# Sharing the layer-0 expert masking products between the Vector and Pool engines, and rescheduling the softmax-weight steps

A Trainium2 kernel in raw Bass, reviewed for correctness before it was run.

## The reference

~~~python
import numpy as np
import jax
import jax.numpy as jnp
def _softmax(x, axis=-1):
    return jax.nn.softmax(x, axis=axis)
def _gelu(x):
    return jax.nn.gelu(x, approximate=True)
def _silu(x):
    return jax.nn.silu(x)
def _sigmoid(x):
    return jax.nn.sigmoid(x)
def _layernorm(x, axis=-1, eps=1e-05):
    m = jnp.mean(x, axis=axis, keepdims=True)
    v = jnp.var(x, axis=axis, keepdims=True)
    return (x - m) / jnp.sqrt(v + eps)
def _scatter_add(tgt, idx, src, axis=0):
    return tgt.at[idx].add(src)
def _segment_sum(src, seg, n):
    return jax.ops.segment_sum(src, seg, n)
kernel_name = 'mk_vit_tower_cls_d2_tok_img1024_r4_52c7d8'
def setup_inputs(seed: int=0):
    np.random.seed(seed)
    _w = jnp.asarray
    def _rec_inputs():
        import jax
        import jax.numpy as jnp
        _rk = jax.random.key(seed)
        x = -0.00016672 + 0.999947 * jax.random.normal(jax.random.fold_in(_rk, 1), (16, 3, 96, 96), jnp.float32)
        cls_tok = 0.02 * jax.random.normal(jax.random.fold_in(_rk, 5), (1, 1, 256), jnp.float32)
        return (x, cls_tok)
    x, cls_tok = _rec_inputs()
    def _L0_tok_setup():
        import jax, jax.numpy as jnp
        import numpy as np
        B, C, H, W = (64, 3, 96, 96)
        P = 16
        HP, WP = (H // P, W // P)
        N = HP * WP
        F = C * P * P
        D = 256
        key = jax.random.key(seed)
        k1, k2, k3, k4, k5 = jax.random.split(key, 5)
        data = jax.random.normal(k1, (B, C, H, W), dtype=jnp.float32)
        lim = 1.0 / np.sqrt(F)
        W_lin = jax.random.uniform(k2, (D, F), minval=-lim, maxval=lim, dtype=jnp.float32)
        b_lin = jax.random.uniform(k3, (D,), minval=-lim, maxval=lim, dtype=jnp.float32)
        class_token = jax.random.normal(k4, (1, 1, D), dtype=jnp.float32)
        position_embeddings = jax.random.normal(k5, (1, N + 1, D), dtype=jnp.float32)
        return {'data': data, 'W_lin': W_lin, 'b_lin': b_lin, 'class_token': class_token, 'position_embeddings': position_embeddings}
    _L0_tok_all = _L0_tok_setup()
    _L0_tok_in = {k: v for k, v in _L0_tok_all.items() if k in ('W_lin', 'b_lin', 'class_token', 'position_embeddings')}
    del _L0_tok_all
    def _L0_attn_setup():
        import jax, jax.numpy as jnp
        import numpy as np
        B, S, D_MODEL = (2, 512, 256)
        H, D = (16, 64)
        D_INNER = H * D
        EPS = 1e-05
        key = jax.random.key(seed)
        ks = jax.random.split(key, 10)
        sc = 0.02
        return {'x': jax.random.normal(ks[0], (B, S, D_MODEL), dtype=jnp.float32), 'Wq': jax.random.normal(ks[1], (D_MODEL, D_INNER), dtype=jnp.float32) * sc, 'Wk': jax.random.normal(ks[2], (D_MODEL, D_INNER), dtype=jnp.float32) * sc, 'Wv': jax.random.normal(ks[3], (D_MODEL, D_INNER), dtype=jnp.float32) * sc, 'Wg': jax.random.normal(ks[4], (D_MODEL, D_INNER), dtype=jnp.float32) * sc, 'Wa': jax.random.normal(ks[5], (D_MODEL, H), dtype=jnp.float32) * sc, 'ba': jax.random.normal(ks[6], (H,), dtype=jnp.float32) * sc, 'Wo': jax.random.normal(ks[7], (D_INNER, D_MODEL), dtype=jnp.float32) * sc, 'gn_w': jnp.ones((D_INNER,), dtype=jnp.float32), 'gn_b': jnp.zeros((D_INNER,), dtype=jnp.float32)}
    _L0_attn_all = _L0_attn_setup()
    _L0_attn_in = {k: v for k, v in _L0_attn_all.items() if k in ('Wq', 'Wk', 'Wv', 'Wg', 'Wa', 'ba', 'Wo', 'gn_w', 'gn_b')}
    del _L0_attn_all
    def _L0_ffn_setup():
        import jax, jax.numpy as jnp
        import numpy as np
        B, N, DIM = (2, 512, 256)
        HEADS, DIM_HEAD, EXPERTS = (8, 64, 8)
        SCALE = DIM_HEAD ** (-0.5)
        key = jax.random.key(seed)
        ks = jax.random.split(key, 6)
        dim_inner = HEADS * DIM_HEAD
        return {'x': jax.random.normal(ks[0], (B, N, DIM), jnp.float32), 'w_q': jax.random.normal(ks[1], (DIM, dim_inner), jnp.float32) * 0.02, 'w_k': jax.random.normal(ks[2], (DIM, dim_inner), jnp.float32) * 0.02, 'w_gate': jax.random.normal(ks[3], (DIM, HEADS * EXPERTS), jnp.float32) * 0.02, 'value_experts': jax.random.normal(ks[4], (EXPERTS, HEADS, DIM, DIM_HEAD), jnp.float32) * 0.02, 'output_experts': jax.random.normal(ks[5], (EXPERTS, HEADS, DIM_HEAD, DIM), jnp.float32) * 0.02}
    _L0_ffn_all = _L0_ffn_setup()
    _L0_ffn_in = {k: v for k, v in _L0_ffn_all.items() if k in ('w_q', 'w_k', 'w_gate', 'value_experts', 'output_experts')}
    del _L0_ffn_all
    def _L1_attn_setup():
        import jax, jax.numpy as jnp
        import numpy as np
        E = 256
        H = 16
        HD = E // H
        R = 8
        T, B = (512, 2)
        def _dora_linear(x, m, V, A, Bm, b):
            Vu = V + Bm @ A
            W = m / (jnp.linalg.norm(Vu) + 1e-08) * Vu
            return x @ W.T + b
        key = jax.random.key(seed)
        ks = jax.random.split(key, 16)
        query = jax.random.normal(ks[0], (T, B, E), dtype=jnp.float32)
        kk = jax.random.normal(ks[1], (T, B, E), dtype=jnp.float32)
        vv = jax.random.normal(ks[2], (T, B, E), dtype=jnp.float32)
        def make_dora(k1, k2, k3, k4):
            w = jax.random.normal(k1, (E, E), dtype=jnp.float32) * E ** (-0.5)
            m = jnp.linalg.norm(w)
            V = w / m
            A = jax.random.normal(k2, (R, E), dtype=jnp.float32) * E ** (-0.5)
            Bm = jax.random.normal(k3, (E, R), dtype=jnp.float32) * 0.01
            b = jax.random.normal(k4, (E,), dtype=jnp.float32) * 0.01
            return (m, V, A, Bm, b)
        mag_q, dir_q, A_q, B_q, bias_q = make_dora(ks[3], ks[4], ks[5], ks[6])
        mag_v, dir_v, A_v, B_v, bias_v = make_dora(ks[7], ks[8], ks[9], ks[10])
        k_w = jax.random.normal(ks[11], (E, E), dtype=jnp.float32) * E ** (-0.5)
        k_b = jax.random.normal(ks[12], (E,), dtype=jnp.float32) * 0.01
        out_w = jax.random.normal(ks[13], (E, E), dtype=jnp.float32) * E ** (-0.5)
        out_b = jax.random.normal(ks[14], (E,), dtype=jnp.float32) * 0.01
        return dict(query=query, key=kk, value=vv, mag_q=mag_q, dir_q=dir_q, A_q=A_q, B_q=B_q, bias_q=bias_q, mag_v=mag_v, dir_v=dir_v, A_v=A_v, B_v=B_v, bias_v=bias_v, k_w=k_w, k_b=k_b, out_w=out_w, out_b=out_b)
    _L1_attn_all = _L1_attn_setup()
    _L1_attn_in = {k: v for k, v in _L1_attn_all.items() if k in ('key', 'value', 'mag_q', 'dir_q', 'A_q', 'B_q', 'bias_q', 'mag_v', 'dir_v', 'A_v', 'B_v', 'bias_v', 'k_w', 'k_b', 'out_w', 'out_b')}
    del _L1_attn_all
    def _L1_ffn_setup():
        import jax, jax.numpy as jnp
        import numpy as np
        N_EXPERT_CAPACITY = 2
        key = jax.random.key(seed)
        k1, k2, k3, k4 = jax.random.split(key, 4)
        B, S, D, E, F = (8, 256, 256, 8, 512)
        x = jax.random.normal(k1, (B, S, D), dtype=jnp.float32)
        choice_w = jax.random.uniform(k2, (E, D), dtype=jnp.float32, minval=-1.0, maxval=1.0) * (1.0 / np.sqrt(D))
        w1 = jax.random.uniform(k3, (E, D, F), dtype=jnp.float32, minval=-1.0, maxval=1.0) * (1.0 / np.sqrt(D))
        w2 = jax.random.uniform(k4, (E, F, D), dtype=jnp.float32, minval=-1.0, maxval=1.0) * (1.0 / np.sqrt(F))
        return {'x': x, 'choice_w': choice_w, 'w1': w1, 'w2': w2}
    _L1_ffn_all = _L1_ffn_setup()
    _L1_ffn_in = {k: v for k, v in _L1_ffn_all.items() if k in ('choice_w', 'w1', 'w2')}
    del _L1_ffn_all
    return {'x': x, 'cls_tok': cls_tok, 'L0_tok_W_lin': _L0_tok_in['W_lin'], 'L0_tok_b_lin': _L0_tok_in['b_lin'], 'L0_tok_class_token': _L0_tok_in['class_token'], 'L0_tok_position_embeddings': _L0_tok_in['position_embeddings'], 'L0_attn_Wq': _L0_attn_in['Wq'], 'L0_attn_Wk': _L0_attn_in['Wk'], 'L0_attn_Wv': _L0_attn_in['Wv'], 'L0_attn_Wg': _L0_attn_in['Wg'], 'L0_attn_Wa': _L0_attn_in['Wa'], 'L0_attn_ba': _L0_attn_in['ba'], 'L0_attn_Wo': _L0_attn_in['Wo'], 'L0_attn_gn_w': _L0_attn_in['gn_w'], 'L0_attn_gn_b': _L0_attn_in['gn_b'], 'L0_ffn_w_q': _L0_ffn_in['w_q'], 'L0_ffn_w_k': _L0_ffn_in['w_k'], 'L0_ffn_w_gate': _L0_ffn_in['w_gate'], 'L0_ffn_value_experts': _L0_ffn_in['value_experts'], 'L0_ffn_output_experts': _L0_ffn_in['output_experts'], 'L1_attn_key': _L1_attn_in['key'], 'L1_attn_value': _L1_attn_in['value'], 'L1_attn_mag_q': _L1_attn_in['mag_q'], 'L1_attn_dir_q': _L1_attn_in['dir_q'], 'L1_attn_A_q': _L1_attn_in['A_q'], 'L1_attn_B_q': _L1_attn_in['B_q'], 'L1_attn_bias_q': _L1_attn_in['bias_q'], 'L1_attn_mag_v': _L1_attn_in['mag_v'], 'L1_attn_dir_v': _L1_attn_in['dir_v'], 'L1_attn_A_v': _L1_attn_in['A_v'], 'L1_attn_B_v': _L1_attn_in['B_v'], 'L1_attn_bias_v': _L1_attn_in['bias_v'], 'L1_attn_k_w': _L1_attn_in['k_w'], 'L1_attn_k_b': _L1_attn_in['k_b'], 'L1_attn_out_w': _L1_attn_in['out_w'], 'L1_attn_out_b': _L1_attn_in['out_b'], 'L1_ffn_choice_w': _L1_ffn_in['choice_w'], 'L1_ffn_w1': _L1_ffn_in['w1'], 'L1_ffn_w2': _L1_ffn_in['w2']}
def reference(x, cls_tok, L0_tok_W_lin, L0_tok_b_lin, L0_tok_class_token, L0_tok_position_embeddings, L0_attn_Wq, L0_attn_Wk, L0_attn_Wv, L0_attn_Wg, L0_attn_Wa, L0_attn_ba, L0_attn_Wo, L0_attn_gn_w, L0_attn_gn_b, L0_ffn_w_q, L0_ffn_w_k, L0_ffn_w_gate, L0_ffn_value_experts, L0_ffn_output_experts, L1_attn_key, L1_attn_value, L1_attn_mag_q, L1_attn_dir_q, L1_attn_A_q, L1_attn_B_q, L1_attn_bias_q, L1_attn_mag_v, L1_attn_dir_v, L1_attn_A_v, L1_attn_B_v, L1_attn_bias_v, L1_attn_k_w, L1_attn_k_b, L1_attn_out_w, L1_attn_out_b, L1_ffn_choice_w, L1_ffn_w1, L1_ffn_w2):
    import jax
    import jax.numpy as jnp
    def _L0_tok_ref(data, W_lin, b_lin, class_token, position_embeddings):
        import jax, jax.numpy as jnp
        import numpy as np
        B, C, H, W = (64, 3, 96, 96)
        P = 16
        HP, WP = (H // P, W // P)
        N = HP * WP
        F = C * P * P
        D = 256
        b = data.shape[0]
        x = data.reshape(b, C, HP, P, WP, P)
        x = x.transpose(0, 2, 4, 1, 3, 5).reshape(b, N, F)
        x = jnp.einsum('bnf,df->bnd', x, W_lin) + b_lin
        cls = jnp.broadcast_to(class_token, (b, 1, D))
        out = jnp.concatenate([cls, x], axis=1) + position_embeddings
        return out
    def _L0_attn_ref(x, Wq, Wk, Wv, Wg, Wa, ba, Wo, gn_w, gn_b):
        import jax, jax.numpy as jnp
        import numpy as np
        B, S, D_MODEL = (2, 512, 256)
        H, D = (16, 64)
        D_INNER = H * D
        EPS = 1e-05
        b, s, _ = x.shape
        q = jax.nn.silu(jnp.einsum('bsm,md->bsd', x, Wq).reshape(b, s, H, D).transpose(0, 2, 1, 3))
        k = jax.nn.silu(jnp.einsum('bsm,md->bsd', x, Wk).reshape(b, s, H, D).transpose(0, 2, 1, 3))
        v = jnp.einsum('bsm,md->bsd', x, Wv).reshape(b, s, H, D).transpose(0, 2, 1, 3)
        log_alpha = -jax.nn.softplus(jnp.einsum('bsm,mh->bsh', x, Wa) + ba)
        cum = jnp.cumsum(log_alpha, axis=1).transpose(0, 2, 1)
        diff = cum[:, :, :, None] - cum[:, :, None, :]
        causal = jnp.tril(jnp.ones((s, s), dtype=bool))
        decay = jnp.exp(jnp.where(causal, diff, -jnp.inf))
        attn = jnp.einsum('bhid,bhjd->bhij', q, k) * decay
        o = jnp.einsum('bhij,bhjd->bhid', attn, v)
        o = o.transpose(0, 2, 1, 3)
        mean = jnp.mean(o, axis=(1, 3), keepdims=True)
        var = jnp.var(o, axis=(1, 3), keepdims=True)
        o = (o - mean) / jnp.sqrt(var + EPS)
        o = o * gn_w.reshape(H, D) + gn_b.reshape(H, D)
        o = o.reshape(b, s, H * D)
        gate = jax.nn.sigmoid(jnp.einsum('bsm,md->bsd', x, Wg))
        return jnp.einsum('bsd,dm->bsm', o * gate, Wo)
    def _L0_ffn_ref(x, w_q, w_k, w_gate, value_experts, output_experts):
        import jax, jax.numpy as jnp
        import numpy as np
        B, N, DIM = (2, 512, 256)
        HEADS, DIM_HEAD, EXPERTS = (8, 64, 8)
        SCALE = DIM_HEAD ** (-0.5)
        b, n, _ = x.shape
        q = (x @ w_q).reshape(b, n, HEADS, DIM_HEAD).transpose(0, 2, 1, 3)
        k = (x @ w_k).reshape(b, n, HEADS, DIM_HEAD).transpose(0, 2, 1, 3)
        gates = jax.nn.sigmoid((x @ w_gate).reshape(b, n, HEADS, EXPERTS).transpose(0, 2, 1, 3))
        sel = jnp.argmax(gates, axis=-1)
        gm = jax.nn.one_hot(sel, EXPERTS, dtype=x.dtype) * gates
        values = jnp.einsum('bhne,ehdk,bnd->bhnk', gm, value_experts, x)
        sim = jnp.einsum('bhid,bhjd->bhij', q * SCALE, k)
        causal_mask = jnp.triu(jnp.ones((n, n), dtype=bool), 1)
        sim = jnp.where(causal_mask, jnp.finfo(sim.dtype).min, sim)
        attn = jax.nn.softmax(sim, axis=-1)
        out = jnp.einsum('bhij,bhjk->bhik', attn, values)
        out = jnp.einsum('bhne,ehkd,bhnk->bhnd', gm, output_experts, out)
        return out.sum(axis=1)
    def _L1_attn_ref(query, key, value, mag_q, dir_q, A_q, B_q, bias_q, mag_v, dir_v, A_v, B_v, bias_v, k_w, k_b, out_w, out_b):
        import jax, jax.numpy as jnp
        import numpy as np
        E = 256
        H = 16
        HD = E // H
        R = 8
        T, B = (512, 2)
        def _dora_linear(x, m, V, A, Bm, b):
            Vu = V + Bm @ A
            W = m / (jnp.linalg.norm(Vu) + 1e-08) * Vu
            return x @ W.T + b
        Tq, Bq, _ = query.shape
        q = _dora_linear(query, mag_q, dir_q, A_q, B_q, bias_q)
        k = query @ k_w.T + k_b
        v = _dora_linear(query, mag_v, dir_v, A_v, B_v, bias_v)
        q = q.reshape(Tq, Bq * H, HD).transpose(1, 0, 2)
        k = k.reshape(Tq, Bq * H, HD).transpose(1, 0, 2)
        v = v.reshape(Tq, Bq * H, HD).transpose(1, 0, 2)
        scale = HD ** (-0.5)
        attn = jnp.einsum('nqd,nkd->nqk', q, k) * scale
        attn = jax.nn.softmax(attn, axis=-1)
        out = jnp.einsum('nqk,nkd->nqd', attn, v)
        out = out.transpose(1, 0, 2).reshape(Tq, Bq, E)
        out = out @ out_w.T + out_b
        return out
    def _L1_ffn_ref(x, choice_w, w1, w2):
        import jax, jax.numpy as jnp
        import numpy as np
        N_EXPERT_CAPACITY = 2
        B, S, D = x.shape
        E = choice_w.shape[0]
        k = S * N_EXPERT_CAPACITY // E
        probs = jax.nn.softmax(jnp.einsum('bsd,ed->bse', x, choice_w), axis=-1)
        G, I = jax.lax.top_k(jnp.swapaxes(probs, -1, -2), k)
        x_in = jnp.take_along_axis(x[:, None, :, :], I[..., None], axis=2)
        h = jax.nn.silu(jnp.einsum('bekd,edf->bekf', x_in, w1))
        x_mlp = jnp.einsum('bekf,efd->bekd', h, w2)
        b_idx = jnp.arange(B)[:, None, None]
        out = jnp.zeros_like(x).at[b_idx, I].add(G[..., None] * x_mlp)
        return out
    h = _L0_tok_ref(x, L0_tok_W_lin, L0_tok_b_lin, L0_tok_class_token, L0_tok_position_embeddings)
    h = jnp.concatenate([jnp.broadcast_to(cls_tok, (h.shape[0], 1, h.shape[2])), h], axis=1)
    h = h + _L0_attn_ref(_layernorm(h, axis=-1), L0_attn_Wq, L0_attn_Wk, L0_attn_Wv, L0_attn_Wg, L0_attn_Wa, L0_attn_ba, L0_attn_Wo, L0_attn_gn_w, L0_attn_gn_b)
    h = h + _L0_ffn_ref(_layernorm(h, axis=-1), L0_ffn_w_q, L0_ffn_w_k, L0_ffn_w_gate, L0_ffn_value_experts, L0_ffn_output_experts)
    h = h + _L1_attn_ref(_layernorm(h, axis=-1), L1_attn_key, L1_attn_value, L1_attn_mag_q, L1_attn_dir_q, L1_attn_A_q, L1_attn_B_q, L1_attn_bias_q, L1_attn_mag_v, L1_attn_dir_v, L1_attn_A_v, L1_attn_B_v, L1_attn_bias_v, L1_attn_k_w, L1_attn_k_b, L1_attn_out_w, L1_attn_out_b)
    h = h + _L1_ffn_ref(_layernorm(h, axis=-1), L1_ffn_choice_w, L1_ffn_w1, L1_ffn_w2)
    return h
_drawn_inputs = setup_inputs
def setup_inputs(seed=0):
    import zlib
    import numpy as np
    out = dict(_drawn_inputs(seed))
    spreads = {'L0_attn_gn_w': (1.0, 0.2), 'L0_attn_gn_b': (0.0, 0.1)}
    factors = {'L0_attn_ba': 32.49,
     'L0_ffn_w_q': 8.0,
     'L0_ffn_w_k': 8.0,
     'L1_attn_bias_q': 64.0,
     'L1_attn_bias_v': 8.0,
     'L1_attn_k_b': 64.0,
     'L1_attn_out_b': 8.0}
    for name, (base, spread) in spreads.items():
        noise = np.random.default_rng([zlib.crc32(name.encode()), seed]).standard_normal(out[name].shape)
        drawn = base * np.exp(spread * noise) if base else spread * noise
        out[name] = jnp.asarray(drawn.astype(out[name].dtype))
    for name, factor in factors.items():
        out[name] = (out[name] * factor).astype(out[name].dtype)
    return out
~~~

## The kernel before

This version passed the check below.

Parts that the change does not touch are left out, as marked.

~~~python
from contextlib import ExitStack
import numpy as np
import concourse.bass as bass
from concourse import mybir
F32 = mybir.dt.float32
F32R = mybir.dt.float32r
BF16 = mybir.dt.bfloat16
I32 = mybir.dt.int32
ALU = mybir.AluOpType
ACT = mybir.ActivationFunctionType
AXX = mybir.AxisListType.X
B, S, D = 16, 38, 256
T = B * S
HB, HT = B // 2, T // 2
NP = 36
KC = D // 128
FC0 = 6
GMAX = 114
H0, C0 = 16, 8
H1, E0, C1 = 8, 8, 4
H2, HD2 = 16, 16
SG = ((0, 128), (128, 128), (256, 128), (384, 128), (512, 96))
E3, F3, CAP = 8, 512, S * 2 // 8
GRP = ((0, 114), (114, 114), (304, 114), (418, 114), (228, 76), (532, 76))
RING = 4
RAW, SPLIT, PIECE = 3, 5, 1024
NX = 20300
NACT = 4 * T
EPS = 1e-5
VEC = dict(b_lin=(0, 2), cls=(2, 2), class_tok=(4, 2), bias_q=(6, 2), k_b=(8, 2), out_b=(10, 2),
           gn_w=(12, 8), gn_b=(20, 8), mag_q=(28, 1), mag_v=(29, 1), even=(30, 1), odd=(31, 1))
NVEC = 32
CST = dict(ident=(0, 128), mean=(128, 128), ones=(256, 128), gn_block=(384, 128), after=(512, 128),
           neg_upto=(640, 128), pos_of=(768, S), image_of=(806, 6 * B), iota=(902, CAP), desc=(911, E0),
           position=(919, S))
NCST = 957
CSB = dict(ident=(0, 128), causal_t=(128, 4 * GMAX), causal_t2=(584, 4 * 76), causal=(888, 4 * GMAX),
           causal2=(1344, 4 * 76), same_pos=(1648, 512), select=(2160, 4096))
NCSB = 6256
def psum_order():
# ... lines 41 to 91 left out
    values1(0, 0)
    for c in range(C1):
        values1(c, 1)
        for i in range(3):
            add("act", "pt1", c, i)
        if c + 1 < C1:
            scores1(c + 1)
        for hf in halves:
            add("act", "pv1", c, hf)
        for e in range(E0):
            for hf in halves:
                add("act", "sel", c, e, hf)
            if e == 1 and c + 1 < C1:
                values1(c + 1, 0)
    norm(2)
# ... lines 107 to 146 left out
PSUM_TILES = psum_order()
TILE_NO = {name: i for i, (name, _) in enumerate(PSUM_TILES)}
READ_NO = {}
# ... lines 150 to 153 left out
def pieces():
# ... lines 155 to 159 left out
    out += [(("qk1", 0), 2 * KC * 128), (("val", 0, 0), KC * 4 * 128)]
    for c in range(C1):
        out.append((("val", c, 1), KC * 4 * 128))
        if c + 1 < C1:
            out += [(("qk1", c + 1), 2 * KC * 128), (("val", c + 1, 0), KC * 4 * 128)]
        out += [(("oexp", c, eq), 4 * D) for eq in range(2)]
    return out
PIECES = pieces()
PIECE_NO = {name: n for n, (name, _) in enumerate(PIECES)}
FIRST_AT = [sum(w for _, w in PIECES[:n]) for n in range(len(PIECES) + 1)]
# ... lines 170 to 172 left out
def build(nc, io):
    with ExitStack() as ctx:
        def sem(name):
            return ctx.enter_context(nc.semaphore(name))
        def sb(name, shape, dt=F32):
            return ctx.enter_context(nc.sbuf_tensor(name, shape, dt))
# ... lines 179 to 184 left out
        w_lo = sb("w_lo", [128, SPLIT, PIECE], F32R)
        act_hi = sb("act_hi", [128, NACT], F32R)
        act_lo = sb("act_lo", [128, NACT], F32R)
        cst = sb("cst", [128, NCST])
        csb_bits = sb("csb", [128, NCSB], mybir.dt.uint16)
# ... lines 190 to 259 left out
        vals = [cut(6 * 128, "p (g n) -> p g n", g=6) for _ in range(2)]
        gout, gout_hi, gout_lo = cut(T), cut(T), cut(T)
        gate, onehot, ohwork = (cut(6 * 64, "p (g n) -> p g n", g=6) for _ in range(3))
        gmax, ohmax = (cut(48, "p (g n) -> p g n", g=6) for _ in range(2))
        negmax1, sum1 = cut(32), [cut(16) for _ in range(2)]
        onehot_t = cut(T // 2, dt=BF16)
        chosen = [cut(T) for _ in range(3)]
        cut = Cut(region_x)
        q2, keven, kodd, o2t = (cut(KC * T, "p (k n) -> p k n", k=KC) for _ in range(4))
# ... lines 269 to 298 left out
        ring = [ctx.enter_context(nc.psum_tensor(f"ring{i}", [128, 512], F32)) for i in range(RING)]
        acc = [[ctx.enter_context(nc.psum_tensor(f"acc{i}{hf}", [128, 512], F32)) for hf in range(2)]
# ... lines 301 to 322 left out
        la_ln_done = sem("la_ln_done")
        la_done = sem("la_done")
        tanh_done = sem("tanh_done")
        steps_done = sem("steps_done")
        gsq_done = sem("gsq_done")
        gsq_read = sem("gsq_read")
        gvar_done = sem("gvar_done")
        gscale_done = sem("gscale_done")
        gn_scaled = sem("gn_scaled")
        gn_shifted = sem("gn_shifted")
        gn_gated = sem("gn_gated")
        og_hi_done = sem("og_hi_done")
        og_lo_done = sem("og_lo_done")
        wo_mms = sem("wo_mms")
        wo_added = sem("wo_added")
        onehot_done = sem("onehot_done")
        exp1_done = sem("exp1_done")
        scale1_done = sem("scale1_done")
        prob1_done = sem("prob1_done")
        vals_done = sem("vals_done")
        gout_split = sem("gout_split")
        masked_hi = sem("masked_hi")
        masked_lo = sem("masked_lo")
        expert_mms = sem("expert_mms")
        experts_added = sem("experts_added")
        dora_done = sem("dora_done")
        dora_sq = sem("dora_sq")
        fro_done = sem("fro_done")
        exp2_done = sem("exp2_done")
        prob2t_done = sem("prob2t_done")
        exp3_done = sem("exp3_done")
        shifted3 = sem("shifted3")
        probs_done = sem("probs_done")
        spread_done = sem("spread_done")
        rank_done = sem("rank_done")
        pick_done = sem("pick_done")
        pickw_done = sem("pickw_done")
        stored = sem("stored")
        gout_hi_done = sem("gout_hi_done")
        before_set = sem("before_set")
        def filled(*name):
            return TILE_NO[name] + 1
        def evacuated(*name):
            return READ_NO[name][1]
        def bank(*name):
            return ring[TILE_NO[name] % RING]
        def last_use(n):
# ... lines 370 to 373 left out
            if kind == "oexp":
                return expert_mms, E0 * i + 4 * name[2] + 4
            last = {"v0": ("v0", i, 5), "qk1": ("k1", i, 1),
                    "val": ("val", *name[1:], 5)}[kind]
# ... lines 378 to 386 left out
        def _(sp):
# ... lines 388 to 401 left out
            for m in range(2 * E3):
                if m == 0:
                    sp.wait_ge(wo_added, 2)
                elif 3 <= m < 6:
                    sp.wait_ge(lo_done, max(n for n in range(len(PIECES)) if n % RAW == m - 3) + 1)
                elif m >= 6:
                    last = ("y", (m - 6) // 2) if m % 2 else ("hid", (m - 6) // 2, 1)
                    sp.wait_ge(tiles_filled, filled(*last))
# ... lines 410 to 417 left out
        def _(pe):
# ... lines 419 to 431 left out
            def norm(n):
                pe.wait_ge(loaded["cst"], 16)
                for hf in range(2):
                    if n == 0:
                        pe.wait_ge(tok_added, 1)
                        pe.wait_ge(dve_evac, evacuated("tok", hf, KC - 1))
                    elif n == 1:
                        pe.wait_ge(wo_added, hf + 1)
                    elif n == 2:
                        pe.wait_ge(experts_added, hf + 1)
                    else:
# ... lines 443 to 497 left out
            def wo(c):
# ... lines 499 to 501 left out
                for mc in range(KC):
                    for hf in range(2):
                        last = three(acc[mc][hf][:, 0:HT], w, (act_hi, act_lo),
                                     (slice(None), slice(768 + 128 * mc, 896 + 128 * mc)),
                                     (slice(None), slice(o + hf * HT, o + (hf + 1) * HT)), c == 0, c == C0 - 1)
# ... lines 507 to 589 left out
                for hf in range(2):
                    project2(("q1", c, hf), w, 0)
                for hf in range(2):
                    project2(("k1", c, hf), w, 256)
                pe.wait_ge(act_evac, evacuated("k1", c, 1))
                for i in range(4):
                    par, small = i % 2, i // 2
                    groups = GRP[4:] if small else GRP[:4]
                    r = groups[0][1]
                    n = len(groups) * r
                    neg = constb("causal2" if small else "causal")
                    p = open_tile("score1", c, i)
                    mm(p[0:r, 0:n], constb("ident")[0:r, 0:r], neg[0:r, 0:n], start=True, stop=True)
                    for x, (t0, r) in enumerate(groups):
                        last = mm(p[0:r, x * r:(x + 1) * r], q1[c % 2][64 * par:64 * par + 64, t0:t0 + r],
                                  k1[c % 2][64 * par:64 * par + 64, t0:t0 + r], start=False, stop=True,
                                  skip_group_check=True)
                    last.then_inc(tiles_filled, 1)
            def through_expert(c, e):
                w = piece("oexp", c, e // 4)
                i = E0 * c + e
                pe.wait_ge(masked_hi, i + 1)
                pe.wait_ge(masked_lo, i + 1)
                o = 608 * (i % 4)
                for mc in range(KC):
                    at = D * (e % 4) + 128 * mc
                    for hf in range(2):
                        last = three(acc[mc][hf][:, 0:HT], w, (act_hi, act_lo), (slice(None), slice(at, at + 128)),
                                     (slice(None), slice(o + hf * HT, o + (hf + 1) * HT)),
                                     i == 0, i == E0 * C1 - 1)
                last.then_inc(expert_mms, 1)
            def values1(c, eq):
                w = piece("val", c, eq)
                for gi, (t0, r) in enumerate(GRP):
                    p = open_tile("val", c, eq, gi)
                    for kc in range(KC):
                        last = three(p[0:r, :], hn2, w, (slice(None), kc, slice(t0, t0 + r)),
                                     (slice(None), slice(512 * kc, 512 * kc + 512)), kc == 0, kc == KC - 1)
                    last.then_inc(tiles_filled, 1)
            scores1(0)
            pe.wait_ge(onehot_done, 1)
            for hf in range(2):
                p = open_tile("onehot_t", hf)
                for gi, (t0, r) in enumerate(GRP):
# ... lines 634 to 637 left out
            values1(0, 0)
            for c in range(C1):
                values1(c, 1)
                pe.wait_ge(prob1_done, 4 * c + 4)
                for i in range(3):
# ... lines 643 to 647 left out
                    last.then_inc(tiles_filled, 1)
                if c + 1 < C1:
                    scores1(c + 1)
                pe.wait_ge(vals_done, c + 1)
# ... lines 652 to 664 left out
                pe.wait_ge(act_evac, evacuated("onehot_t", 1))
                for e in range(E0 + 2):
                    if e == 2:
                        if c + 1 < C1:
                            values1(c + 1, 0)
                        if c == 0:
                            pe.wait_ge(wo_added, 2)
                    if e >= 2:
                        through_expert(c, e - 2)
                    if e < E0:
                        sel = constb("select")[0:64, (e * C1 + c) * 128:(e * C1 + c + 1) * 128]
                        for hf in range(2):
                            p = open_tile("sel", c, e, hf)
                            mm(p[:, 0:HT], sel, onehot_t[0:64, hf * HT:(hf + 1) * HT],
                               start=True, stop=True).then_inc(tiles_filled, 1)
            norm(2)
# ... lines 681 to 829 left out
        def _(act):
            stepped = [0]
            A = nc.scalar.activation
# ... lines 833 to 882 left out
            for c in range(C0 + 2):
# ... lines 884 to 916 left out
                if c >= 2:
# ... lines 918 to 921 left out
                    o = 608 * (l % 4)
                    A(act_hi[:, o:o + T], osb[l % 2], ACT.Copy).then_inc(og_hi_done, 1)
            act.wait_ge(dve_evac, evacuated("dora", 1, 1))
            for w in range(2):
# ... lines 926 to 948 left out
            for hf in range(2):
                act.wait_ge(tiles_filled, filled("onehot_t", hf))
                A(onehot_t[0:64, hf * HT:(hf + 1) * HT], bank("onehot_t", hf)[0:64, 0:HT],
                  ACT.Copy).then_inc(act_evac, 1)
            split(15)
            for c in range(C1):
                for i in range(3):
                    r = GMAX if i < 2 else 76
                    if c:
                        act.wait_ge(tiles_filled, filled("pv1", c - 1, 1))
                    act.wait_ge(tiles_filled, filled("pt1", c, i))
                    A(prob1t[i][0:r, :], bank("pt1", c, i)[0:r, 0:4 * r], ACT.Copy).then_inc(act_evac, 1)
                if c + 1 < C1:
                    scores1(c + 1)
                for hf in range(2):
                    if c:
                        act.wait_ge(gout_split, c)
                    act.wait_ge(tiles_filled, filled("pv1", c, hf))
                    A(gout[:, hf * HT:(hf + 1) * HT], bank("pv1", c, hf)[:, 0:HT], ACT.Copy).then_inc(act_evac, 1)
                act.wait_ge(act_evac, evacuated("pv1", c, 1))
                if c:
                    act.wait_ge(masked_hi, E0 * c)
                A(gout_hi.bitcast(F32R), gout, ACT.Copy).then_inc(gout_hi_done, 1)
                for e in range(E0):
                    i = E0 * c + e
                    if i >= 3:
                        act.wait_ge(masked_hi, i - 2)
                        act.wait_ge(masked_lo, i - 2)
                    for hf in range(2):
                        act.wait_ge(tiles_filled, filled("sel", c, e, hf))
                        A(chosen[i % 3][:, hf * HT:(hf + 1) * HT], bank("sel", c, e, hf)[:, 0:HT],
                          ACT.Copy).then_inc(act_evac, 1)
                    for n in SPLITS1[c].get(e, ()):
                        split(n)
            norm(2)
            act.wait_ge(dora_done, 1)
            for hf in range(2):
                t0 = hf * HT
                for mc in range(KC):
                    act.wait_ge(tiles_filled, filled("q2", hf, mc))
                    p = bank("q2", hf, mc)
                    A(q2[:, mc, t0:t0 + HT], p[:, 0:HT], ACT.Identity, bias=col("bias_q", mc),
                      scale=fro[:, 8:9]).then_inc(act_evac, 1)
                    act.wait_ge(tiles_filled, filled("k2", hf, mc))
                    p = bank("k2", hf, mc)
                    A(keven[:, mc, t0:t0 + HT], p[:, 0:HT], ACT.Identity, bias=kb_even_odd[:, 0, mc:mc + 1],
                      scale=col("even"))
                    A(kodd[:, mc, t0:t0 + HT], p[:, 0:HT], ACT.Identity, bias=kb_even_odd[:, 1, mc:mc + 1],
                      scale=col("odd")).then_inc(act_evac, 1)
# ... lines 998 to 1035 left out
        def _(dve):
            V = nc.vector
# ... lines 1038 to 1042 left out
            def norm(n, position_major=False):
# ... lines 1044 to 1052 left out
                for hf in range(2):
                    dve.wait_ge(rstd_done, 2 * n + hf + 1)
                    dve.wait_ge(dve_evac, evacuated("mean", n, hf))
                    if position_major:
                        for kc in range(KC):
                            o = hn[:, kc, :].rearrange("p (s b) -> p b s", b=B)[:, hf * HB:(hf + 1) * HB, :]
                            last = V.tensor_tensor(o, images(hc[:, hf, kc]), images(rstd[:, hf]), ALU.mult)
                    else:
                        last = V.tensor_tensor(hn[:, :, hf * HT:(hf + 1) * HT], hc[:, hf],
                                               rstd[:, hf].unsqueeze(1).to_broadcast([128, KC, HT]), ALU.mult)
                    last.then_inc(normed, 1)
            dve.wait_ge(loaded["vec"], 16)
# ... lines 1065 to 1091 left out
            split_norm(0)
            V.tensor_scalar(kb_even_odd[:, 0, :], cols("k_b"), col("even"), None, ALU.mult)
            V.tensor_scalar(kb_even_odd[:, 1, :], cols("k_b"), col("odd"), None, ALU.mult)
            V.tensor_scalar(half_b[:, :], cols("gn_b"), 0.5, None, ALU.mult)
            dve.wait_ge(loaded["rows"], 16)
            dve.wait_ge(tiles_filled, filled("la"))
# ... lines 1098 to 1104 left out
            for r, a, b in both:
                last = V.scalar_tensor_tensor(la_abs[0:r, a:b, :], la[0:r, a:b, :], -1.0, la[0:r, a:b, :],
                                              ALU.mult, ALU.max)
            last.then_inc(la_abs_done, 1)
            def v_tiles(quad):
# ... lines 1110 to 1117 left out
            for c in range(C0 + 2):
                if c < C0:
                    if c % 4 == 0:
                        v_tiles(c // 4)
                    for i in range(4):
# ... lines 1123 to 1125 left out
                        V.scalar_tensor_tensor(dst[:, hf * HT:(hf + 1) * HT], tanh_qk[i], 1.0,
                                               bank(name, c, hf)[:, 0:HT], ALU.add, ALU.mult).then_inc(dve_evac, 1)
                if c >= 2:
                    l = c - 2
                    dve.wait_ge(gscale_done, l + 1)
                    o = osb[l % 2].rearrange("p (b s) -> p b s", s=S)
                    V.tensor_tensor(o, o, gscale[l % 2].unsqueeze(2).to_broadcast([128, B, S]),
                                    ALU.mult).then_inc(gn_scaled, 1)
                if 1 <= c <= C0:
                    l = c - 1
# ... lines 1136 to 1142 left out
                if c < C0:
                    for i in range(4):
# ... lines 1145 to 1150 left out
                        V.scalar_tensor_tensor(part1(att, i), bank("score0", c, i)[0:r, 0:n], 0.25,
                                               part1(decay, i), ALU.mult, ALU.mult).then_inc(dve_evac, 1)
                if c >= 2:
                    l = c - 2
# ... lines 1155 to 1157 left out
                    V.scalar_tensor_tensor(osb[l % 2], tanh_g[l % 3], 1.0, osb[l % 2], ALU.add,
                                           ALU.mult).then_inc(gn_gated, 1)
                if 1 <= c <= C0:
                    l = c - 1
# ... lines 1162 to 1165 left out
                    dve.wait_ge(dve_evac, evacuated("gn", l))
                    settle(V.tensor_tensor(gvar, gmean[:, 0:16], gmean[:, 0:16], ALU.mult))
                    settle(V.tensor_tensor(gvar, gmean[:, 16:32], gvar, ALU.subtract))
                    V.tensor_scalar(gvar, gvar, 0.0, EPS, ALU.max, ALU.add).then_inc(gvar_done, 1)
                if c >= 2:
# ... lines 1171 to 1173 left out
                    dve.wait_ge(gn_gated, l + 1)
                    V.tensor_tensor(act_lo[:, o:o + T], osb[l % 2], act_hi[:, o:o + T].bitcast(F32),
                                    ALU.subtract).then_inc(og_lo_done, 1)
            for w in range(2):
# ... lines 1178 to 1198 left out
            for r, a, b in both:
                n = b - a
                eight = lambda t: t[0:r, a:b, :].rearrange("p g (h e) -> p (g h) e", e=E0)
                flat = lambda t: t[0:r, a:b, :].rearrange("p g n -> p (g n)")
                settle(V.tensor_reduce(flat(gmax), eight(gate), AXX, ALU.max))
                settle(V.tensor_tensor(eight(ohwork), eight(gate),
                                       flat(gmax).unsqueeze(2).to_broadcast([r, 8 * n, E0]), ALU.is_equal))
                settle(V.tensor_tensor(eight(ohwork), eight(ohwork),
                                       const("desc")[0:r, :].unsqueeze(1).to_broadcast([r, 8 * n, E0]), ALU.mult))
                settle(V.tensor_reduce(flat(ohmax), eight(ohwork), AXX, ALU.max))
                last = V.tensor_tensor(eight(onehot), eight(ohwork),
                                       flat(ohmax).unsqueeze(2).to_broadcast([r, 8 * n, E0]), ALU.is_equal)
            last.then_inc(onehot_done, 1)
            dve.wait_ge(onehot_done, 1)
            def scores1(c):
                for i in range(4):
                    r, n = (GMAX, 4) if i < 2 else (76, 2)
                    dve.wait_ge(tiles_filled, filled("score1", c, i))
                    p3 = bank("score1", c, i)[0:r, 0:n * r].rearrange("p (x j) -> p x j", x=n)
                    nm = negmax1[0:r, 4 * i:4 * i + n]
                    if c:
                        dve.wait_ge(dve_evac, evacuated("score1", c - 1, i))
                    settle(V.tensor_reduce(nm, p3, AXX, ALU.max, negate=True))
                    V.tensor_tensor(part1(prob1[c % 2], i).rearrange("p (x j) -> p x j", x=n), p3,
                                    nm.unsqueeze(2).to_broadcast([r, n, r]), ALU.add).then_inc(dve_evac, 1)
                for i in range(4):
                    r, n = (GMAX, 4) if i < 2 else (76, 2)
                    g0_, g1_ = (0, 4) if i < 2 else (4, 6)
                    dve.wait_ge(exp1_done, 4 * c + i + 1)
                    sm = sum1[c % 2][0:r, 4 * i:4 * i + n]
                    settle(V.tensor_reduce(sm, part1(prob1[c % 2], i).rearrange("p (x j) -> p x j", x=n),
                                           AXX, ALU.add))
                    settle(V.reciprocal(sm, sm))
                    V.tensor_tensor(sm, sm, gmax[0:r, g0_:g1_, 2 * c + i % 2], ALU.mult).then_inc(scale1_done, 1)
            def values1(c, eq):
                for gi, (_, r) in enumerate(GRP):
                    dve.wait_ge(tiles_filled, filled("val", c, eq, gi))
                    p = bank("val", c, eq, gi)
                    out = vals[c % 2][0:r, gi, :]
                    for e in range(4):
                        data = p[0:r, 128 * e:128 * e + 128]
                        if eq == 0 and e == 0:
                            settle(V.tensor_copy(out, data))
                            continue
                        pick8 = onehot[0:r, gi, E0 * 2 * c + 4 * eq + e:E0 * (2 * c + 2):E0]
                        if e == 0:
                            dve.wait_ge(dve_evac, evacuated("val", c, 0, gi))
                        last = V.copy_predicated(out.rearrange("p (h k) -> p h k", h=2),
                                                 pick8.bitcast(I32).unsqueeze(2).to_broadcast([r, 2, 64]),
                                                 data.rearrange("p (h k) -> p h k", h=2))
                        if e < 3:
                            settle(last)
                    last.then_inc(dve_evac, 1)
            scores1(0)
            values1(0, 0)
            for c in range(C1):
                values1(c, 1)
                if c + 1 < C1:
                    scores1(c + 1)
                dve.wait_ge(gout_hi_done, c + 1)
                if c:
                    dve.wait_ge(masked_lo, E0 * c)
                V.tensor_tensor(gout_lo, gout, gout_hi, ALU.subtract).then_inc(gout_split, 1)
                for e in range(E0):
                    i = E0 * c + e
                    if e == 2 and c + 1 < C1:
                        values1(c + 1, 0)
                    if i >= 4:
                        dve.wait_ge(expert_mms, i - 3)
                    o = T * (i % 4)
                    dve.wait_ge(act_evac, evacuated("sel", c, e, 1))
                    V.tensor_tensor(act_hi[:, o:o + T], gout_hi, chosen[i % 3], ALU.mult).then_inc(masked_hi, 1)
            dve.wait_ge(expert_mms, E0 * C1)
            for hf in range(2):
                for mc in range(KC):
                    hh = h[:, mc, hf * HT:(hf + 1) * HT]
                    last = V.tensor_tensor(hh, hh, acc[mc][hf][:, 0:HT], ALU.add)
                last.then_inc(experts_added, 1)
            dve.wait_ge(experts_added, 2)
            norm(2, position_major=True)
            dve.wait_ge(dora_done, 1)
            dve.wait_ge(tiles_filled, filled("q2", 0, 0))
            V.memset(v2[:, :, :, 16:17], 1.0)
            for sg, (t0, r) in enumerate(SG):
                dve.wait_ge(tiles_filled, filled("v2", sg))
                p = bank("v2", sg)
                V.scalar_tensor_tensor(v2[0:r, sg, :, 0:16], p[0:r, 0:D].rearrange("p (h n) -> p h n", h=H2),
                                       fro[0:r, 9:10], rows[0:r, 16:16 + D].rearrange("p (h n) -> p h n", h=H2),
                                       ALU.mult, ALU.add).then_inc(dve_evac, 1)
            for part in range(2):
                rows2, n = (128, 512) if part == 0 else (96, 128)
                for j in range(4):
                    dve.wait_ge(tiles_filled, filled("score2", j, part))
# ... lines 1292 to 1303 left out
            for sg in range(5):
                for qd in range(SG[sg][1] // 32):
# ... lines 1306 to 1310 left out
                    V.tensor_tensor(o2[rows2, sg, :].rearrange("p (h n) -> p h n", h=H2), p3[:, :, 0:16],
                                    rden2[rows2, sg, :].unsqueeze(2).to_broadcast([32, H2, 16]),
                                    ALU.mult).then_inc(dve_evac, 1)
            for hf in range(2):
                for mc in range(KC):
# ... lines 1316 to 1339 left out
            for r, a, b in both:
                last = V.tensor_tensor(probs[0:r, a:b, :], pwork[0:r, a:b, :],
                                       psum3[0:r, a:b, :].to_broadcast([r, b - a, E3]), ALU.mult)
            last.then_inc(probs_done, 1)
            dve.wait_ge(tiles_filled, filled("probs_t"))
# ... lines 1345 to 1380 left out
        def _(pool):
            G = nc.gpsimd
            G.memset(eps_col[:, :], EPS)
            G.memset(one_col[:, :], 1.0).then_inc(consts_set, 1)
            pool.wait_ge(loaded["cst"], 16)
            G.memset(minus_half[:, :], -0.5)
            G.memset(exponents[:, 0:2], 0.5)
            G.memset(exponents[:, 2:4], -1.0).then_inc(consts_set, 1)
            pool.wait_ge(consts_set, 2)
            stepped = [0]
            def settle(ins):
                ins.then_inc(pool_step, 1)
                stepped[0] += 1
                pool.wait_ge(pool_step, stepped[0])
            def split(n):
                width = PIECES[n][1]
                pool.wait_ge(hi_done, n + 1)
                G.tensor_tensor(w_lo[:, n % SPLIT, 0:width], raw[:, n % RAW, 0:width],
                                w_hi[:, n % SPLIT, 0:width].bitcast(F32), ALU.subtract).then_inc(lo_done, 1)
            def decay_steps(c):
                if c >= 2:
                    pool.wait_ge(tiles_filled, filled("decay", c - 2, 2))
                for i in range(3):
                    if i < 2:
# ... lines 1405 to 1408 left out
                        G.tensor_tensor(out, take, const("neg_upto")[0:r, 0:r].unsqueeze(1).to_broadcast([r, n, r]),
                                        ALU.mult).then_inc(steps_done, 1)
                    else:
                        r = 76
                        for par in range(2):
                            out = steps[c % 2][2][0:r, 152 * par:152 * par + 152].rearrange("p (x i) -> p x i", x=2)
                            take = la[0:r, 4:6, 2 * c + par].unsqueeze(2).to_broadcast([r, 2, r])
                            last = G.tensor_tensor(out, take, const("neg_upto")[0:r, 0:r].unsqueeze(1)
                                                   .to_broadcast([r, 2, r]), ALU.mult)
                        last.then_inc(steps_done, 1)
            for n in range(SPLIT):
                split(n)
            pool.wait_ge(la_done, 1)
            decay_steps(0)
            for c in range(C0 + 2):
                if c + 1 < C0:
                    decay_steps(c + 1)
                if c >= 2:
                    l = c - 2
                    pool.wait_ge(gscale_done, l + 1)
                    pool.wait_ge(gn_scaled, l + 1)
                    o = osb[l % 2].rearrange("p (b s) -> p b s", s=S)
                    G.tensor_tensor(o, o, gshift[l % 2].unsqueeze(2).to_broadcast([128, B, S]),
# ... lines 1432 to 1434 left out
                if 1 <= c <= C0:
                    l = c - 1
                    pool.wait_ge(gvar_done, l + 1)
                    settle(G.tensor_tensor(gstd, gvar, minus_half[:, :], ALU.pow))
                    settle(G.tensor_scalar(gscale[l % 2], gstd, col("gn_w", l), 0.5, ALU.mult, ALU.mult))
                    settle(G.tensor_tensor(gtmp, gmean[:, 0:16], gscale[l % 2], ALU.mult))
                    settle(G.tensor_scalar(gtmp, gtmp, -1.0, None, ALU.mult))
                    G.tensor_scalar(gshift[l % 2], gtmp, half_b[:, l:l + 1], None, ALU.add).then_inc(gscale_done, 1)
            split(14)
            pool.wait_ge(fro_done, 1)
            settle(G.tensor_tensor(fro[:, 6:8], fro[:, 4:6], exponents[:, 0:2], ALU.pow))
            settle(G.tensor_scalar(fro[:, 6:8], fro[:, 6:8], 1e-8, None, ALU.add))
            settle(G.tensor_tensor(fro[:, 6:8], fro[:, 6:8], exponents[:, 2:4], ALU.pow))
            mags = vec[:, VEC["mag_q"][0]:VEC["mag_q"][0] + 2]
            G.tensor_tensor(fro[:, 8:10], fro[:, 6:8], mags, ALU.mult).then_inc(dora_done, 1)
            def weight1(c):
                for i in range(4):
                    r, n = (GMAX, 4) if i < 2 else (76, 2)
                    pool.wait_ge(scale1_done, 4 * c + i + 1)
                    p3 = part1(prob1[c % 2], i).rearrange("p (x j) -> p x j", x=n)
                    G.tensor_tensor(p3, p3, sum1[c % 2][0:r, 4 * i:4 * i + n].unsqueeze(2).to_broadcast([r, n, r]),
                                    ALU.mult).then_inc(prob1_done, 1)
            weight1(0)
            split(15)
            for c in range(C1):
                pool.wait_ge(dve_evac, evacuated("val", c, 1, 5))
                for r, a, b in ((GMAX, 0, 4), (76, 4, 6)):
                    for par in range(2):
                        v3 = vals[c % 2][0:r, a:b, 64 * par:64 * par + 64]
                        last = G.tensor_tensor(v3, v3, gmax[0:r, a:b, 2 * c + par].unsqueeze(2)
                                               .to_broadcast([r, b - a, 64]), ALU.mult)
                last.then_inc(vals_done, 1)
                for e in range(E0):
                    if e == 2 and c + 1 < C1:
                        weight1(c + 1)
                    i = E0 * c + e
                    if i >= 4:
                        pool.wait_ge(expert_mms, i - 3)
                    o = T * (i % 4)
                    pool.wait_ge(gout_split, c + 1)
                    pool.wait_ge(act_evac, evacuated("sel", c, e, 1))
                    G.tensor_tensor(act_lo[:, o:o + T], gout_lo, chosen[i % 3], ALU.mult).then_inc(masked_lo, 1)
                    for n in SPLITS1[c].get(e, ()):
                        split(n)
            pool.wait_ge(probs_done, 1)
            image_of = const("image_of").rearrange("p (g b) -> p g b", g=6)
            for r, g in ((GRP[g][1], g) for g in range(6)):
                last = G.tensor_tensor(pspread[0:r, g].rearrange("p (b e) -> p b e", e=E3),
                                       probs[0:r, g, :].unsqueeze(1).to_broadcast([r, B, E3]),
                                       image_of[0:r, g].unsqueeze(2).to_broadcast([r, B, E3]), ALU.mult)
            last.then_inc(spread_done, 1)
            pool.wait_ge(pick_done, 1)
            G.tensor_tensor(pickw[0:S, :].rearrange("p (a c) -> p a c", c=CAP),
                            pick[0:S, :].rearrange("p (a c) -> p a c", c=CAP),
                            ptt[0:S, 0:128].unsqueeze(2).to_broadcast([S, 128, CAP]), ALU.mult).then_inc(pickw_done, 1)
def constants():
    f = np.zeros((128, NCST), np.float32)
    b = np.zeros((128, NCSB), np.float32)
    def put(a, table, name, v):
        o, n = table[name]
        a[:v.shape[0], o:o + n] = v.reshape(v.shape[0], -1)
    i = np.arange(128)
    put(f, CST, "ident", np.eye(128))
# ... lines 1498 to 1506 left out
    put(f, CST, "iota", np.tile(np.arange(CAP), (128, 1)))
    put(f, CST, "position", np.tile(np.arange(S), (128, 1)))
    put(f, CST, "desc", np.tile(E0 - np.arange(E0), (128, 1)))
    put(b, CSB, "ident", np.eye(128))
    for suffix, r in (("", GMAX), ("2", 76)):
        t = np.arange(r)
        seen = (t[:, None] // S == t[None] // S) & (t[:, None] >= t[None])
        put(b, CSB, "causal" + suffix, np.tile(np.where(seen, 0, -1e30), (1, 4)))
        put(b, CSB, "causal_t" + suffix, np.tile(np.where(seen.T, 0, -30000.0), (1, 4)))
    put(b, CSB, "same_pos", np.tile(np.where(i[:, None] % 32 // B == np.arange(32)[None] // B, 0, -1e30), (1, 16)))
    sel = np.zeros((H1, E0, E0, C1, 2, 64))
    for e in range(E0):
        for hd in range(H1):
            sel[hd, e, e, hd // 2, hd % 2, :] = 1
    put(b, CSB, "select", sel.reshape(64, -1))
    bits = (b.view(np.uint32) >> 16).astype(np.uint16)
    return f, bits
# ... lines 1524 to 1579 left out
def kernel(**inputs):
# ... lines 1581 to 1584 left out
    io = {n: nc.dram_tensor(f"in_{n}", a.shape, mybir.dt.from_np(a.dtype), kind="ExternalInput").ap()
          for n, a in arrays.items()}
    io["out"] = nc.dram_tensor("out_t", (D, T), F32, kind="ExternalOutput").ap()
# ... lines 1588 to 1591 left out
~~~

## The change

The low-part products `gout_lo * chosen` for the eight experts of a chunk were all done on Pool. The change gives odd experts to the Vector engine and leaves even ones on Pool, so neither engine paces the expert matmuls alone. The semaphores become per engine: `masked_dve` counts every expert, and `masked_pool` counts every second one. The reciprocal and gate scaling move out of `scores1` into `weights1`, spread over experts 2 to 5 of the previous chunk, and Pool's `weight1` moves to the last expert slot.

~~~diff
--- before.py
+++ after.py
@@ -340,10 +340,10 @@
         scale1_done = sem("scale1_done")
         prob1_done = sem("prob1_done")
         vals_done = sem("vals_done")
         gout_split = sem("gout_split")
-        masked_hi = sem("masked_hi")
-        masked_lo = sem("masked_lo")
+        masked_dve = sem("masked_dve")
+        masked_pool = sem("masked_pool")
         expert_mms = sem("expert_mms")
         experts_added = sem("experts_added")
         dora_done = sem("dora_done")
         dora_sq = sem("dora_sq")
@@ -607,10 +607,10 @@
                     last.then_inc(tiles_filled, 1)
             def through_expert(c, e):
                 w = piece("oexp", c, e // 4)
                 i = E0 * c + e
-                pe.wait_ge(masked_hi, i + 1)
-                pe.wait_ge(masked_lo, i + 1)
+                pe.wait_ge(masked_dve, i + 1)
+                pe.wait_ge(masked_pool, i // 2 + 1)
                 o = 608 * (i % 4)
                 for mc in range(KC):
                     at = D * (e % 4) + 128 * mc
                     for hf in range(2):
@@ -966,15 +966,15 @@
                     act.wait_ge(tiles_filled, filled("pv1", c, hf))
                     A(gout[:, hf * HT:(hf + 1) * HT], bank("pv1", c, hf)[:, 0:HT], ACT.Copy).then_inc(act_evac, 1)
                 act.wait_ge(act_evac, evacuated("pv1", c, 1))
                 if c:
-                    act.wait_ge(masked_hi, E0 * c)
+                    act.wait_ge(masked_dve, E0 * c)
                 A(gout_hi.bitcast(F32R), gout, ACT.Copy).then_inc(gout_hi_done, 1)
                 for e in range(E0):
                     i = E0 * c + e
                     if i >= 3:
-                        act.wait_ge(masked_hi, i - 2)
-                        act.wait_ge(masked_lo, i - 2)
+                        act.wait_ge(masked_dve, i - 2)
+                        act.wait_ge(masked_pool, (i - 3) // 2 + 1)
                     for hf in range(2):
                         act.wait_ge(tiles_filled, filled("sel", c, e, hf))
                         A(chosen[i % 3][:, hf * HT:(hf + 1) * HT], bank("sel", c, e, hf)[:, 0:HT],
                           ACT.Copy).then_inc(act_evac, 1)
@@ -1220,9 +1220,10 @@
                         dve.wait_ge(dve_evac, evacuated("score1", c - 1, i))
                     settle(V.tensor_reduce(nm, p3, AXX, ALU.max, negate=True))
                     V.tensor_tensor(part1(prob1[c % 2], i).rearrange("p (x j) -> p x j", x=n), p3,
                                     nm.unsqueeze(2).to_broadcast([r, n, r]), ALU.add).then_inc(dve_evac, 1)
-                for i in range(4):
+            def weights1(c, some=range(4)):
+                for i in some:
                     r, n = (GMAX, 4) if i < 2 else (76, 2)
                     g0_, g1_ = (0, 4) if i < 2 else (4, 6)
                     dve.wait_ge(exp1_done, 4 * c + i + 1)
                     sm = sum1[c % 2][0:r, 4 * i:4 * i + n]
@@ -1249,16 +1250,17 @@
                         if e < 3:
                             settle(last)
                     last.then_inc(dve_evac, 1)
             scores1(0)
+            weights1(0)
             values1(0, 0)
             for c in range(C1):
                 values1(c, 1)
                 if c + 1 < C1:
                     scores1(c + 1)
                 dve.wait_ge(gout_hi_done, c + 1)
                 if c:
-                    dve.wait_ge(masked_lo, E0 * c)
+                    dve.wait_ge(masked_pool, E0 // 2 * c)
                 V.tensor_tensor(gout_lo, gout, gout_hi, ALU.subtract).then_inc(gout_split, 1)
                 for e in range(E0):
                     i = E0 * c + e
                     if e == 2 and c + 1 < C1:
@@ -1266,9 +1268,14 @@
                     if i >= 4:
                         dve.wait_ge(expert_mms, i - 3)
                     o = T * (i % 4)
                     dve.wait_ge(act_evac, evacuated("sel", c, e, 1))
-                    V.tensor_tensor(act_hi[:, o:o + T], gout_hi, chosen[i % 3], ALU.mult).then_inc(masked_hi, 1)
+                    last = V.tensor_tensor(act_hi[:, o:o + T], gout_hi, chosen[i % 3], ALU.mult)
+                    if e % 2:
+                        last = V.tensor_tensor(act_lo[:, o:o + T], gout_lo, chosen[i % 3], ALU.mult)
+                    last.then_inc(masked_dve, 1)
+                    if 2 <= e < 6 and c + 1 < C1:
+                        weights1(c + 1, (e - 2,))
             dve.wait_ge(expert_mms, E0 * C1)
             for hf in range(2):
                 for mc in range(KC):
                     hh = h[:, mc, hf * HT:(hf + 1) * HT]
@@ -1464,17 +1471,18 @@
                         last = G.tensor_tensor(v3, v3, gmax[0:r, a:b, 2 * c + par].unsqueeze(2)
                                                .to_broadcast([r, b - a, 64]), ALU.mult)
                 last.then_inc(vals_done, 1)
                 for e in range(E0):
-                    if e == 2 and c + 1 < C1:
+                    if e % 2 == 0:
+                        i = E0 * c + e
+                        if i >= 4:
+                            pool.wait_ge(expert_mms, i - 3)
+                        o = T * (i % 4)
+                        pool.wait_ge(gout_split, c + 1)
+                        pool.wait_ge(act_evac, evacuated("sel", c, e, 1))
+                        G.tensor_tensor(act_lo[:, o:o + T], gout_lo, chosen[i % 3], ALU.mult).then_inc(masked_pool, 1)
+                    elif e == E0 - 1 and c + 1 < C1:
                         weight1(c + 1)
-                    i = E0 * c + e
-                    if i >= 4:
-                        pool.wait_ge(expert_mms, i - 3)
-                    o = T * (i % 4)
-                    pool.wait_ge(gout_split, c + 1)
-                    pool.wait_ge(act_evac, evacuated("sel", c, e, 1))
-                    G.tensor_tensor(act_lo[:, o:o + T], gout_lo, chosen[i % 3], ALU.mult).then_inc(masked_lo, 1)
                     for n in SPLITS1[c].get(e, ()):
                         split(n)
             pool.wait_ge(probs_done, 1)
             image_of = const("image_of").rearrange("p (g b) -> p g b", g=6)
~~~

## The check

The check is the build for the chip, then a run in the instruction-level simulator with its race detector on. The run must end, and the outputs must be finite and agree with the reference within bounds. The ways it can end:

A. it passes
B. a data race: two accesses to the same memory (SBUF, PSUM or DRAM) that nothing orders, a PSUM bank conflict among them
C. a semaphore race: a wait that different increments can meet, or an increment or clear that is not ordered with a wait and can change what the wait sees
D. deadlock or hang: instructions wait on each other for ever, whether the build finds the cycle, the simulator stops, or the run times out
E. NaN or inf turns up in an output or on the way
F. wrong values: finite, but they differ from the reference by more than the check allows
G. a read of memory that was never written or still holds another tile's data, or an access out of bounds
H. the build refuses the kernel: no space, an operand or instruction that the hardware rules do not allow, or a check of the builder such as low-precision accumulation
I. the chip stops the program with an error

## The review, before the run

**Counts.** `i = 8c + e`, so the parity of `i` is the parity of `e`.
- DVE increments `masked_dve` once per expert, on the last product of the trip. For odd `e` that is the `act_lo` product. The unsignalled `act_hi` product before it is covered because the engine completes in order, and the old code relies on that with `last.then_inc`.
- PE waits `masked_dve >= i + 1` and `masked_pool >= i // 2 + 1`. For i=4 that is 3 (experts 0, 2, 4), and for i=5 it is also 3. Both are right.
- ACT reuses `chosen[i % 3]` after `masked_dve >= i - 2` and `masked_pool >= (i - 3) // 2 + 1`. For i=5 that is 2 (experts 0 and 2), and for i=6 it is also 2, since expert 3 belongs to DVE. Safe.
- Before rewriting `gout_lo`, DVE waits `masked_pool >= E0 // 2 * c`, which is 4c and covers all Pool reads of earlier chunks. Each semaphore has one incrementing engine.

**act_lo slots.** Pool writes slots 0 and 2, and DVE writes 1 and 3. Both wait `expert_mms >= i - 3`, so the matmul of `i - 4` has finished. In chunk 0 the `wo` matmuls precede the `sel` tiles on PE, which orders their reads. Safe.

**sum1, prob1, negmax1.** `weights1(c+1)` rewrites `sum1[(c+1) % 2]` in chunk c. Its old reader `weight1(c-1)` precedes Pool's chunk c-1 masks, and DVE has waited `masked_pool >= 4c`. `scale1_done` still rises in the order 4c+i. `negmax1` keeps its `dve_evac` wait.

**Deadlock.** `exp1_done` for c+1 comes from ACT before `gout_hi`, so DVE can take it at e=2..5. Pool's `weight1(c+1)` at e=7 needs DVE only up to e=5, which needs PE only up to `sel(c,5)` and `through_expert(c,1)`. `prob1_done` is needed only in chunk c+1. Odd-slot splits lose a wait but still follow `hi_done`. No cycle appears.

**gout_lo on DVE.** This is the doubtful place. DVE writes it with `V.tensor_tensor(gout_lo, gout, gout_hi, ALU.subtract).then_inc(gout_split, 1)`. Formerly only Pool read it, after `pool.wait_ge(gout_split, c + 1)`. Now DVE reads it at e=1, and DVE never waits on `gout_split`.

Other waits between that write and the read at i = 8c+1 might cover it:
- `expert_mms >= 8c - 2` concerns the previous chunk.
- `act_evac` for `sel(c,1,1)` comes from ACT, which in that trip waited on DVE and Pool only for `masked_dve >= 8c - 1` and `masked_pool >= 4c`. Neither includes work of chunk c.
- PE issues `sel(c,1)` before any `through_expert` of chunk c. Its ring banks were last the `pv1` tiles, read by ACT.

No visible chain reaches the subtraction. By e=3 it is covered: ACT's copy for i=8c+3 waits `masked_dve >= 8c + 1`, which lies after the subtraction in DVE order. Only e=1 is open, once per chunk.

The write-after-read direction is closed: ACT waits `masked_dve >= E0 * c` before `gout_hi`, and DVE waits `gout_hi_done`.

The Trainium skill's Vector engine page (VectorE: DVE Perf Modes) says a same-engine read-after-write is not made safe by program order. It also reports that one intervening DVE operation hid the stale read in its measurements. Here two `act_hi` products intervene, so values would probably come out right. A detector that orders by semaphores would still see no edge. The kernel itself uses `settle` or a self-wait for every visible dependence of this kind, for example `dve.wait_ge(onehot_done, 1)` and ACT's wait on `evacuated("pv1", c, 1)` before reading `gout`.

**Numerics, dtypes and space.** The operands and the F32R destination are the same as Pool's, and Vector already wrote `act_lo` in the earlier layer. No new buffers are added, and no uninitialised read was found.

Least trust: the e=1 low product on DVE, which lacks `dve.wait_ge(gout_split, c + 1)`.

Chances: A 20%, B 73%, C 1%, D 3%, E 0.5%, F 1%, G 0.5%, H 0.5%, I 0.5%.

Forecast: B

## The result

The version failed with a data race.

~~~text
RaceCondition: Single-core race (core 0)
READ(region_x) without proper synchronization with prior op WRITE(region_x) which is DVE instruction #276, but this READ is only synchronized with DVE instructions through #275.
Prior Instruction I-5214 : DVE TensorTensor wait:S[gout_hi_done]>=1 out=[dt.float32@region_x_set+8832:[[20300, 128], [1, 608]]] in=[dt.float32@region_x_set+7616:[[20300, 128], [1, 608]], dt.float32@region_x_set+8224:[[20300, 128], [1, 608]]] op=AluOpType.subtract  update:S[gout_split]++1
Current Instruction I-5219 : DVE TensorTensor out=[dt.float32r@act_lo_set+608:[[2432, 128], [1, 608]]] in=[dt.float32@region_x_set+8832:[[20300, 128], [1, 608]], dt.float32@region_x_set+11664:[[20300, 128], [1, 608]]] op=AluOpType.mult  update:S[masked_dve]++1
~~~

## The repair

A later version passed the same check. Against the failing version:

~~~diff
--- before.py
+++ after.py
@@ -1262,18 +1262,19 @@
                     dve.wait_ge(masked_pool, E0 // 2 * c)
                 V.tensor_tensor(gout_lo, gout, gout_hi, ALU.subtract).then_inc(gout_split, 1)
                 for e in range(E0):
                     i = E0 * c + e
                     if e == 2 and c + 1 < C1:
                         values1(c + 1, 0)
                     if i >= 4:
                         dve.wait_ge(expert_mms, i - 3)
                     o = T * (i % 4)
+                    dve.wait_ge(gout_split, c + 1)
                     dve.wait_ge(act_evac, evacuated("sel", c, e, 1))
                     last = V.tensor_tensor(act_hi[:, o:o + T], gout_hi, chosen[i % 3], ALU.mult)
                     if e % 2:
                         last = V.tensor_tensor(act_lo[:, o:o + T], gout_lo, chosen[i % 3], ALU.mult)
                     last.then_inc(masked_dve, 1)
                     if 2 <= e < 6 and c + 1 < C1:
                         weights1(c + 1, (e - 2,))
             dve.wait_ge(expert_mms, E0 * C1)
             for hf in range(2):
~~~

## Why

The fault is a read after write inside the Vector engine that no semaphore orders. The writer is unchanged:

`V.tensor_tensor(gout_lo, gout, gout_hi, ALU.subtract).then_inc(gout_split, 1)`

The change gave the same engine a reader:

`last = V.tensor_tensor(act_lo[:, o:o + T], gout_lo, chosen[i % 3], ALU.mult)`

Before the change only Pool read `gout_lo`, behind `pool.wait_ge(gout_split, c + 1)`. Moving the odd experts' product to Vector moved the read but not that wait.

The message matches this pair. I-5214 waits `S[gout_hi_done]>=1`, so it is the subtraction of chunk 0. It writes offset 8832 and updates `gout_split`. I-5219 reads 8832 and writes `act_lo_set+608`, so `i % 4` is 1.

Its other input is at 11664. Counting the cuts in order from `gout_lo` at 8832, 608 words reach 9440. Then three of 384, two of 48, one of 32, two of 16 and one of 304 reach 11056. That is `chosen[0]`, so 11664 is `chosen[1]`. With `i % 3 = 1` and `i % 4 = 1` in chunk 0, the trip is `i = 1`, the first odd expert. This takes a cut to count 4-byte words, which the printed offsets fit.

On that trip Vector's only wait in the loop is `act_evac` for `sel(0, 1, 1)`, because `i >= 4` is false. ACT makes that copy with no wait on `masked_dve`, because `i >= 3` is false. PE issues both halves of that `sel` tile before any `through_expert` of the chunk. So nothing Vector has heard by then postdates the subtraction, DVE #276. The tool says the read is synchronized only through #275. Which instruction #275 is, and which wait proves it, is not shown.

From `e = 3` on the code has a chain. ACT's copy for `i = 8c + 3` waits `masked_dve >= 8c + 1`, a Vector instruction after the subtraction. By the printed code, only `e = 1` of each chunk is exposed. The run stopped at the first report, so chunks 1 to 3 are not shown.

The repair adds one line to every expert trip, before its products:

`dve.wait_ge(gout_split, c + 1)`

Only the subtraction increments `gout_split`, once per chunk, so reaching `c + 1` means that chunk's subtraction has completed. This is a real ordering by completion, not a way of quieting the detector. It passed the same check, and it is the only line that differs.

By order of code, the wait at `e = 0` already orders every later read in the chunk. Those at `e = 1` to `7` are then already met. A single wait at the odd read would suffice as well, not run.

The renamed semaphores, the halved `masked_pool` counts, the `weights1` split and the later `weight1` stand unchanged in the passing version. They have no part in the fault.

## On a chip

The Trainium skill's "VectorE: DVE Perf Modes" page says that Vector's pipeline drain does not make a same-engine read-after-write safe, but that one intervening Vector operation removed the stale reads it measured. Here the `act_hi` products of `e = 0` and `e = 1` lie between the write and the read, so stale `gout_lo` values look unlikely on a chip but nothing guarantees their absence. No chip run of this kernel is shown.

## The review in hindsight

The review was right in letter and in place. The deciding step was to list every wait between the subtraction and the read at `i = 8c+1` and ask what each one proves: "Neither includes work of chunk c." For this read it did not let program order on one engine stand in for a semaphore. It also did not let the two intervening `act_hi` products settle the matter: they bear on the values, while the detector looks for an edge.

The missing line it named, `dve.wait_ge(gout_split, c + 1)`, is the line the repair adds. The tool's offsets confirm the trip it chose, `e = 1`, in chunk 0.

Its argument that `e = 3` and later are covered through `masked_dve` is sound by code, although no run tests it separately. Its safe verdicts on the counts, slots and deadlock agree with the repaired version, which keeps all that code and passed.

## What to carry to other kernels

When work moves from one engine to another, list the waits the old engine made for each operand and carry each over, even where the new engine is the operand's producer. Program order on the Vector engine is not an ordering for a read after a write: the reader needs an explicit drain before it, or a wait that leads back, directly or through another engine's waits, to the producer's own increment or to one on a later compute instruction of that engine. Check the first trips of a loop by themselves, since guards such as `if i >= 3` and `if i >= 4` drop waits there. Check the first trips of each later chunk too, since the waits that do run there may reach back only to the chunk before.
